# A change to a kernel

A Trainium2 kernel in raw Bass. Each change is traced through the code before it is run; then its result is given, and at the end why.

## The inputs

From the reference program:

~~~python
kernel_name = 'mk_prb_d1_jaxref_r4_48e697'
_drawn_inputs = setup_inputs
def setup_inputs(seed: int=0):
    np.random.seed(seed)
    _w = jnp.asarray
    def _L0_attn_setup():
        import jax, jax.numpy as jnp
        import numpy as np
        B, N, D = (4, 1024, 256)
        H, F = (16, 128)
        HD = D // H
        key = jax.random.key(seed)
        k1, k2, k3, k4, k5 = jax.random.split(key, 5)
        x = jax.random.normal(k1, (B, N, D), dtype=jnp.float32)
        W_qkv = jax.random.normal(k2, (3 * D, D), dtype=jnp.float32) * np.sqrt(2.0 / D)
        proj = jax.random.normal(k3, (H, HD, F), dtype=jnp.float32) / np.sqrt(HD)
        W_out = jax.random.normal(k4, (D, D), dtype=jnp.float32) * np.sqrt(2.0 / D)
        b_out = jnp.zeros((D,), dtype=jnp.float32)
        return {'x': x, 'W_qkv': W_qkv, 'proj': proj, 'W_out': W_out, 'b_out': b_out}
    _L0_attn_in = _L0_attn_setup()
    def _L0_ffn_setup():
        import jax, jax.numpy as jnp
        import numpy as np
        from jax import lax
        D = 256
        H = 1024
        E = 8
        TOPK = 2
        key = jax.random.key(seed)
        ks = jax.random.split(key, 7)
        s = 0.02
        return {'x': jax.random.normal(ks[0], (2, 512, D), dtype=jnp.float32), 'W1': jax.random.normal(ks[1], (E, D, H), dtype=jnp.float32) * s, 'b1': jnp.zeros((E, H), dtype=jnp.float32), 'W2': jax.random.normal(ks[2], (E, H, D), dtype=jnp.float32) * s, 'b2': jnp.zeros((E, D), dtype=jnp.float32), 'Wr': jax.random.normal(ks[3], (D, E), dtype=jnp.float32) * s, 'br': jnp.zeros((E,), dtype=jnp.float32)}
    _L0_ffn_in = _L0_ffn_setup()
    _d = {'L0_attn_x': _L0_attn_in['x'], 'L0_attn_W_qkv': _L0_attn_in['W_qkv'], 'L0_attn_proj': _L0_attn_in['proj'], 'L0_attn_W_out': _L0_attn_in['W_out'], 'L0_attn_b_out': _L0_attn_in['b_out'], 'L0_ffn_W1': _L0_ffn_in['W1'], 'L0_ffn_b1': _L0_ffn_in['b1'], 'L0_ffn_W2': _L0_ffn_in['W2'], 'L0_ffn_b2': _L0_ffn_in['b2'], 'L0_ffn_Wr': _L0_ffn_in['Wr'], 'L0_ffn_br': _L0_ffn_in['br']}
    _x0 = _d['L0_attn_x']
    _d['L0_attn_x'] = jax.random.normal(jax.random.fold_in(jax.random.key(seed), 1), (8, 512, 256), dtype=_x0.dtype)
    del _x0
    return _d
def setup_inputs(seed=0):
    import zlib
    import numpy as np
    out = dict(_drawn_inputs(seed))
    spreads = {'L0_attn_b_out': (0.0, 0.1),
     'L0_ffn_b1': (0.0, 0.319),
     'L0_ffn_b2': (0.0, 0.1),
     'L0_ffn_br': (0.0, 0.1)}
    factors = {'L0_attn_proj': 3.951}
    for name, (base, spread) in spreads.items():
        noise = np.random.default_rng([zlib.crc32(name.encode()), seed]).standard_normal(out[name].shape)
        drawn = base * np.exp(spread * noise) if base else spread * noise
        out[name] = jnp.asarray(drawn.astype(out[name].dtype))
    for name, factor in factors.items():
        out[name] = (out[name] * factor).astype(out[name].dtype)
    return out
~~~

## The kernel

This version passes the check below. Parts that the changes do not touch are left out, as marked.

~~~python
import concourse.bass as bass
from concourse import mybir
F32 = mybir.dt.float32
F32R = mybir.dt.float32r
BF16 = mybir.dt.bfloat16
I32 = mybir.dt.int32
U32 = mybir.dt.uint32
ACT = mybir.ActivationFunctionType
ALU = mybir.AluOpType
AX_X = mybir.AxisListType.X
P = 128
NB, NTOK, D = 8, 512, 256
TOKENS = NB * NTOK
HEADS, HD, FEAT = 16, 16, 128
KT = D // P
NT = NTOK // P
E, HID = 8, 1024
MT = HID // P
T = 384
SUB = T // P
CAP = TOKENS + T
TT = -(-TOKENS // T)
FAR = 65536.0
THIRD = 21846
ROWW = 272
W_COL, TOK_COL = D, D + E
SKIP = E * CAP
EPS = 1e-5
QKVR = 3 * D + E
PAIRS = HEADS // 2
# ... lines 31 to 37 stand in the diff
def constants():
    import numpy as np
    c = np.zeros((P, C_END), np.float32)
    p = np.arange(P)
    c[:, C_ID:C_ID + P] = np.eye(P)
    c[:, C_TRI:C_TRI + P] = p[:, None] < p[None, :]
    c[:, C_SLOT:C_SLOT + NT * E] = np.tile(np.arange(E) * CAP - SKIP, NT)
    c[:, C_TOK:C_TOK + NB * NT] = (NT * p[:, None, None] + NTOK * np.arange(NB)[:, None] + np.arange(NT)).reshape(P, -1)
    c[:, C_PAD:C_PAD + SUB] = p[:, None] + P * np.arange(SUB) + TOKENS
    c[:, C_EPS] = 1e-8 * DOWN * (p % 32 >= HD)
    c[:, C_T:C_T + TT] = np.arange(TT)
    c[:, C_LIM:C_LIM + E] = np.arange(E) * CAP - 2 * P
    c[:, C_OFF:C_OFF + E * TT] = (np.arange(E)[:, None] * CAP + T * np.arange(TT)).reshape(-1)
    return c
def build(nc, x, w_in, proj, w_out, b_out, experts, b1, b2, br, consts, out):
    xg = nc.dram_tensor("xg", (E * CAP, ROWW), F32, kind="Internal").ap()
    x_rows = x.rearrange("b (p t) d -> b p t d", p=P)
    out_rows = out[0:TOKENS, :].rearrange("(b p t) d -> b p t d", t=NT, p=P)
    place = [nc.sbuf_base + 63 & ~63]
    def sb_at(name, shape, dt, offset):
        return nc.alloc_sbuf_tensor_at(name, shape, dt, offset=offset)
    def sb(name, shape, dt):
        n = 2 if dt == BF16 else 4
        for s in shape[1:]:
            n *= s
        at = place[0]
        place[0] += (n + 63) // 64 * 64
        assert place[0] <= nc.sbuf_usable_end, (name, place[0])
        return sb_at(name, shape, dt, at)
    cst = sb("cst", [P, C_END], F32)
    ident = cst[:, C_ID:C_ID + P]
    tri = sb("tri", [P, P], BF16)
    ones = sb("ones", [P, P], BF16)
    minus = sb("minus", [P, P], F32R)
    zrows = sb("zrows", [P, ROWW], F32)
    b1T = sb("b1T", [P, E * MT], F32)
    b2bc = sb("b2bc", [P, E * D], F32)
    counts = sb("counts", [P, 8, 16], F32)
    counts_i = sb("counts_i", [P, 4, 16], I32)
    tile_nums = sb("tile_nums", [P, E, 3], I32)
    first_row = sb("first_row", [P, E * TT], I32)
    short = sb("short", [P, E * TT], F32)
    r_wt = place[0]
    WTh = sb("WTh", [P, KT, QKVR], F32R)
    WTl = sb("WTl", [P, KT, QKVR], F32R)
    r_wo = place[0]
    WOh = sb("WOh", [P, KT, D], F32R)
    WOl = sb("WOl", [P, KT, D], F32R)
    stacked_proj = sb("stacked_proj", [P, HEADS, FEAT], F32R)
    br_bc = sb("br_bc", [P, E], F32)
    bo_bc = sb("bo_bc", [P, D], F32)
    r_xin = place[0]
    xin = sb("xin", [P, NT, D], F32)
    xres = sb("xres", [P, NT, D], F32)
    xn = sb("xn", [P, NT, D], F32)
    rows = sb("rows", [P, NT, ROWW], F32)
    stats = sb("stats", [P, NT, 6], F32)
    mv = sb("mv", [P, NT, 2], F32)
# ... lines 96 to 102 stand in the diff
    msk = sb("msk", [P, NT, E], F32)
    mskb = sb("mskb", [P, NT, E], BF16)
    dlt = sb("dlt", [P, NT, E], F32)
    ex = sb("ex", [P, NT, E], F32)
    exm = sb("exm", [P, NT, E], F32)
    esum = sb("esum", [P, NT], F32)
    erec = sb("erec", [P, NT], F32)
    cum = sb("cum", [P, NT + 1, E], F32)
    cumb = sb("cumb", [P, NT, E], BF16)
    totb = sb("totb", [P, E], BF16)
    slotf = sb("slotf", [P, 2, NT * E], F32)
    slots = sb("slots", [P, NT * E], U32)
    tie = sb("tie", [P, NT], BF16)
    ordered = slotf[:, 0, :].rearrange("p (n e) -> p n e", n=NT)
    tied, tied_i = counts[0:1, 7, 0:1], counts_i[0:1, 3, 15:16]
    e_ring = sb("e_ring", [P, 4, 512], F32)
    kv_sb = sb("kv_sb", [P, 512], F32)
    st_w = sb("st_w", [P, HEADS, 32], F32)
    rec = sb("rec", [P, NT, HEADS], F32)
    r_num = place[0]
    att_sb = sb("att_sb", [P, 4, 512], F32)
    at = sb("at", [P, NT, D], F32)
    ath = sb("ath", [P, 2, 512], F32R)
    atl = sb("atl", [P, 2, 512], F32R)
    o_sb = sb("o_sb", [P, NT, D], F32)
    r_qp = place[0]
    qp = sb("qp", [P, HEADS, 512], F32)
    r_kp = place[0]
    kp = sb("kp", [P, 2, 2048], F32)
    vext = sb("vext", [P, NT, HEADS, 32], F32)
    kdh = sb("kdh", [P, 2, 512], F32R)
    kdl = sb("kdl", [P, 2, 512], F32R)
    r_xt = place[0]
    xTh = sb("xTh", [P, KT, 512], F32R)
    xTl = sb("xTl", [P, KT, 512], F32R)
# ... lines 138 to 143 left out
    win = sb_at("win", [P, KT, QKVR], F32, r_qp)
    wout = sb_at("wout", [P, KT, D], F32, r_qp + 6208)
    praw = sb_at("praw", [P, HEADS, FEAT], F32, r_qp + 8256)
    phi = sb_at("phi", [P, HEADS, FEAT], F32R, r_qp + 16448)
# ... lines 148 to 151 left out
    gxh = sb_at("gxh", [P, KT, T], F32R, r_xt)
    gxl = sb_at("gxl", [P, KT, T], F32R, r_xt + 3 * KB)
    grow = sb_at("grow", [P, SUB, ROWW], F32, r_xin)
    gblk = sb_at("gblk", [P, T // 32, KT, 32], F32, r_xin)
    gtok = sb_at("gtok", [P, SUB, E + 8], F32, r_xin + 3 * KB)
    gx32 = sb_at("gx32", [P, T // 32, KT, 32], F32, r_xin + 8 * KB)
# ... lines 158 to 172 left out
        return nc.alloc_psum_tensor(name, [P, 512], F32)
    F = [bank(f"F{i}") for i in range(4)]
    WK = [bank(f"WK{i}") for i in range(2)]
    NUM, DEN = bank("NUM"), bank("DEN")
    T_BANK = [WK[0], NUM]
    QK_BANK = [NUM, WK[0], WK[1], WK[0]]
    V_BANK = [WK[1], NUM, DEN, NUM]
    KV, STATE, POS = DEN, WK[0], DEN
    ATT_BANK = [NUM, WK[0], WK[1], DEN]
    TOK_BANK = [WK[1], DEN, WK[0], NUM]
    AT_BANK = [WK[0], WK[1]]
    PROJ_BANK = [WK[1], NUM]
    ATT_LAST = [NUM, DEN, WK[0], WK[1]]
    PROJ_LAST = [WK[1], WK[0]]
    COUNT = NUM
    Y_BANK = [NUM, DEN, WK[0]]
    sem = nc.alloc_semaphore
    s_cst = sem("s_cst")
    s_w = sem("s_w")
    s_br = sem("s_br")
    s_b1 = sem("s_b1")
    s_wo = sem("s_wo")
    s_zero = sem("s_zero")
    s_one = sem("s_one")
    s_ones = sem("s_ones")
    s_praw = sem("s_praw")
    s_warm = sem("s_warm")
    s_unit = sem("s_unit")
    s_wTh = sem("s_wTh")
    s_setup = sem("s_setup")
# ... lines 203 to 208 stand in the diff
    qk_full = sem("qk_full")
    v_full = sem("v_full")
    pos_full = sem("pos_full")
    pos_read = sem("pos_read")
    state_full = sem("state_full")
    proj_full = sem("proj_full")
    f_full = sem("f_full")
    exp_done = sem("exp_done")
    feat = sem("feat")
    kv_done = sem("kv_done")
    kv_rdy = sem("kv_rdy")
    state_rdy = sem("state_rdy")
    attn_done = sem("attn_done")
    att_rdy = sem("att_rdy")
    tok_full = sem("tok_full")
    rec_rdy = sem("rec_rdy")
    at_rdy = sem("at_rdy")
    at_full = sem("at_full")
    ath_rdy = sem("ath_rdy")
    atl_rdy = sem("atl_rdy")
    xth_rdy = sem("xth_rdy")
    xtl_rdy = sem("xtl_rdy")
    qkh_rdy = sem("qkh_rdy")
    qkl_rdy = sem("qkl_rdy")
    qkr_full = sem("qkr_full")
    atr_full = sem("atr_full")
    sk_ld = sem("sk_ld")
    sq_ld = sem("sq_ld")
    lraw_rdy = sem("lraw_rdy")
    v_rdy = sem("v_rdy")
# ... lines 239 to 244 left out
    sent_more = sem("sent_more")
    xres_rdy = sem("xres_rdy")
    o_rdy = sem("o_rdy")
    row_st = sem("row_st")
    tot_rdy = sem("tot_rdy")
    route_rdy = sem("route_rdy")
    step = sem("step")
    b2_ld = sem("b2_ld")
    pad_st = sem("pad_st")
    trash_st = sem("trash_st")
    cnt_rdy = sem("cnt_rdy")
    raw_ld = sem("raw_ld")
    wh_rdy = sem("wh_rdy")
    w1_rdy = sem("w1_rdy")
    w1_ld = sem("w1_ld")
    b1_rdy = sem("b1_rdy")
    w_rdy = sem("w_rdy")
    grow_ld = sem("grow_ld")
    grow_free = sem("grow_free")
    gx_full = sem("gx_full")
    gx_turned = sem("gx_turned")
    gxh_rdy = sem("gxh_rdy")
    gxl_rdy = sem("gxl_rdy")
    h_full = sem("h_full")
    gelu = sem("gelu")
    hh_rdy = sem("hh_rdy")
    hl_rdy = sem("hl_rdy")
    y_full = sem("y_full")
    ytmp_rdy = sem("ytmp_rdy")
    y_rdy = sem("y_rdy")
    added = sem("added")
# ... lines 276 to 283 stand in the diff
    ROWS_INC = 16 * 5
    STACK_INC = 16 * 12
    SENT_INC = 16 * NT * 2
    MORE_INC = 16 * NT * (E - 2)
    def tile_of(e, t):
        return nc.s_assert_within(t + e * TT, 0, E * TT - 1,
                                  skip_runtime_bounds_check_because="an expert has at most TT tiles")
    def wait(eng, s, n):
        if not isinstance(n, int) or n > 0:
            eng.wait_ge(s, n)
    def place_of(pair):
        return 2 * (pair % 4) + pair // 4
    def stack(eng, dst, src, parts, done):
        for turn in range(len(parts)):
            for r in range(4):
                part = parts[(r + turn) % len(parts)]
                eng.dma_start(dst[32 * part:32 * part + 32, place_of(r):place_of(r) + 2, :].bitcast(F32),
                              src[32 * r:32 * r + 32, :, :].bitcast(F32)).then_inc(done, 16)
    def load_raw_on(eng):
        def load_raw(e):
            eng.dma_start(wraw[:, 0:2048], experts[e][:, 0:2048]).then_inc(raw_ld, 16)
            eng.dma_start(wraw[:, 2048:4096], experts[e][:, 2048:4096]).then_inc(raw_ld, 16)
        return load_raw
    block_ctx = nc.Block()
# ... lines 308 to 314 stand in the diff
        sp.dma_start(praw[SROWS - 1:SROWS, :, :], proj[SROWS - 1:SROWS]).then_inc(s_praw, 16)
        sp.dma_start(wout[:, :, :], w_out).then_inc(s_wo, 16)
        sp.dma_start(br_bc[:, :], br.partition_broadcast(P)).then_inc(s_br, 16)
        sp.wait_ge(s_one, 1)
        for stacked in (Sk, Sq):
            sp.dma_start(stacked[96:97, :, :].bitcast(F32),
                         atl[0:1, 0:1, :].bitcast(F32).to_broadcast([1, PAIRS, 512])).then_inc(s_ones, 16)
        sp.dma_start(b1T[:, :], b1).then_inc(s_b1, 16)
        sp.dma_start(bo_bc[:, :], b_out.partition_broadcast(P)).then_inc(xres_ld, 16)
        def load_x(b):
            wait(sp, xn_rdy, b)
            sp.dma_start(xin[:, :, :], x_rows[b]).then_inc(x_ld, 16)
        def load_xres(b):
            sp.wait_ge(o_rdy, 2 * b + 2)
            sp.dma_start(xres[:, :, :], x_rows[b]).then_inc(xres_ld, 16)
        def stack_k(b):
            sp.wait_ge(qkh_rdy, 4 * b + 2)
            wait(sp, f_full, 32 * b - 16)
            stack(sp, Sk, kdh, (0, 2), sk_ld)
            sp.wait_ge(qkl_rdy, 4 * b + 2)
            stack(sp, Sk, kdl, (1,), sk_ld)
        def stack_q(b):
            sp.wait_ge(qkh_rdy, 4 * b + 4)
            wait(sp, f_full, 32 * b)
            stack(sp, Sq, qdh, (0, 2), sq_ld)
            sp.wait_ge(qkl_rdy, 4 * b + 4)
            stack(sp, Sq, qdl, (1,), sq_ld)
        def store_o(b):
            sp.wait_ge(o_rdy, 2 * b + 4)
            sp.dma_start(out_rows[b], o_sb[:, :, :]).then_inc(row_st, 16)
        load_x(1)
# ... lines 346 to 371 left out
        def load_first_rows():
            sp.wait_ge(grow_free, 1)
            for s in range(SUB):
                for k in range(KT):
                    sp.dma_start(grow[:, s, k * P:(k + 1) * P].rearrange("p (i a) -> p i a", a=32),
                                 xg[s * P:(s + 1) * P, 0:D].rearrange("p (i k a) -> k p i a", k=KT, a=32)[k]).then_inc(grow_ld, 16)
# ... lines 378 to 424 left out
    def _(pe):
# ... lines 426 to 429 left out
        def tokens_T(b, k, bank=None):
            if k == 0:
                pe.wait_ge(xn_rdy, b + 1)
            for n in range(NT):
                last = nc.tensor.transpose((bank or T_BANK[k])[:, n * P:(n + 1) * P],
                                           xn[:, n, k * P:(k + 1) * P], ident)
            last.then_inc(xT_full, 1)
        def qk_group(b, i):
# ... lines 438 to 440 left out
            for k in range(KT):
                last = mm3(QK_BANK[i][:, :], WTh[:, k, col:col + P], WTl[:, k, col:col + P],
                           xTh[:, k, :], xTl[:, k, :], k == 0, k == KT - 1)
# ... lines 444 to 448 left out
        def v_logits(b, n):
            tok = slice(n * P, (n + 1) * P)
            for k in range(KT):
                last = mm3(V_BANK[n][:, 0:D + E], xTh[:, k, tok], xTl[:, k, tok],
                           WTh[:, k, 2 * D:QKVR], WTl[:, k, 2 * D:QKVR], k == 0, k == KT - 1)
# ... lines 454 to 460 left out
        def unit(b, u):
            wait(pe, feat, 32 * b + u - 3)
            if u < 16:
# ... lines 464 to 466 left out
                for s in range(2):
                    pr = 2 * c + s
                    last = nc.tensor.matmul(F[c][:, s * D:(s + 1) * D], Sk[0:SROWS, place_of(pr), n * P:(n + 1) * P],
                                            stacked_proj[0:SROWS, 2 * pr:2 * pr + 2, :], start=True, stop=True)
            else:
# ... lines 472 to 474 left out
                last = nc.tensor.matmul(F[h % 4][:, :], stacked_proj[0:SROWS, h, :], Sq[0:SROWS, place_of(h // 2), :],
# ... lines 476 to 485 left out
        def state_T(b):
            for c in range(4):
                last = nc.tensor.transpose(STATE[:, c * P:(c + 1) * P], kv_sb[:, c * P:(c + 1) * P], ident)
# ... lines 489 to 497 left out
        def to_tokens(b, n):
            if n == 0:
                pe.wait_ge(att_rdy, 4 * b + 4)
            for c in range(4):
                last = nc.tensor.transpose(TOK_BANK[n][:, c * P:(c + 1) * P], att_sb[:, c, n * P:(n + 1) * P], ident)
            last.then_inc(tok_full, 1)
        def to_heads(b, g):
            if g == 0:
                pe.wait_ge(at_rdy, 4 * b + 4)
            for n in range(NT):
                last = nc.tensor.matmul(AT_BANK[g][:, n * P:(n + 1) * P], at[:, n, g * P:(g + 1) * P], ident,
# ... lines 509 to 523 left out
        def first_rows_T():
            pe.wait_ge(grow_ld, FIRST_ROWS_INC)
            for k in range(KT):
                for s in range(SUB):
                    last = nc.tensor.transpose(WK[k][:, s * P:(s + 1) * P],
                                               grow[:, s, k * P:(k + 1) * P], ident)
            last.then_inc(gx_full, 1)
        def iteration(b, first=False):
            for u in range(32):
# ... lines 533 to 539 left out
                if u == 2:
                    if not first:
                        pe.wait_ge(att_rdy, 4 * b - 2)
                    tokens_T(b + 1, 0)
# ... lines 544 to 547 left out
                    tokens_T(b + 1, 1)
# ... lines 549 to 629 left out
        def final_iteration(b):
            for u in range(32):
# ... lines 632 to 656 left out
                    pe.wait_ge(pos_read, b + 2)
                    to_tokens(b - 1, 3)
                if u == 8:
                    pe.wait_ge(at_rdy, 4 * b - 2)
                    kv(b, 0)
                if u == 10:
                    to_heads(b - 1, 0)
                    to_heads(b - 1, 1)
                if u == 11:
                    kv(b, 1)
                if u == 12:
                    heads_rest(b - 1, 0)
                    heads_rest(b - 1, 1)
                if u == 14:
                    project(b - 1, 0)
                    project(b - 1, 1)
                if u == 15:
                    kv(b, 2)
                if u == 19:
                    kv(b, 3)
                if u == 22:
                    pe.wait_ge(kv_rdy, b + 1)
                    state_T(b)
                if u == 24:
                    pe.wait_ge(state_rdy, b + 1)
                    pe.wait_ge(o_rdy, 2 * b + 2)
                    attend(b, 0, ATT_LAST)
                if u == 27:
                    first_rows_T()
                if u == 28:
                    attend(b, 1, ATT_LAST)
# ... lines 688 to 693 stand in the diff
                                        start=first, stop=last)
            pe.wait_ge(xth_rdy, 1)
            for i in range(2):
                term(i, 0, WTh, xTh, first=True)
            pe.wait_ge(s_setup, 1)
            for i in range(2):
                term(i, 0, WTl, xTh)
            pe.wait_ge(xth_rdy, 2)
            for i in range(2):
                term(i, 1, WTh, xTh)
                term(i, 1, WTl, xTh)
            pe.wait_ge(xtl_rdy, 1)
            for i in range(2):
                term(i, 0, WTh, xTl)
            pe.wait_ge(xtl_rdy, 2)
            for i in range(2):
                term(i, 1, WTh, xTl, last=True).then_inc(qk_full, 1)
        pe.wait_ge(s_warm, 1)
        for _ in range(WARM):
# ... lines 713 to 720 stand in the diff
        pe.wait_ge(s_setup, 3)
        v_logits(0, 0)
        qk_rest(0, 1)
        pe.wait_ge(qkl_rdy, 1)
        v_logits(0, 1)
        v_logits(0, 2)
        pe.wait_ge(v_rdy, 2)
        v_logits(0, 3)
        pe.wait_ge(v_rdy, 1)
        qk_group(0, 2)
        qk_rest(0, 2)
        pe.wait_ge(qkl_rdy, 2)
        qk_group(0, 3)
        pe.wait_ge(v_rdy, NT)
        prefix(0)
        qk_rest(0, 3)
        pe.wait_ge(qkl_rdy, 4)
        pe.wait_ge(s_ones, 32)
        pe.wait_ge(s_stack, 1)
        iteration(0, first=True)
        with pe.Fori(1, NB - 1) as b:
            iteration(b)
        final_iteration(NB - 1)
        def ffn1(g, w, m, n=SUB):
            w1 = [t[w][:, 0:2048].rearrange("p (k h) -> p k h", k=KT) for t in (wh, wl)]
            hid = slice(m * P, (m + 1) * P)
            pe.wait_ge(gelu, MT * g + m + 1)
            for k in range(KT):
                last = mm3(F[m % 4][:, 0:n * P], w1[0][:, k, hid], w1[1][:, k, hid],
                           gxh[:, k, 0:n * P], gxl[:, k, 0:n * P], k == 0, k == KT - 1)
# ... lines 751 to 824 left out
    def _(act):
# ... lines 826 to 829 left out
        def projections_hi():
            act.wait_ge(s_praw, 32)
            A(phi[64:96, :, :], praw[64:96, :, :], ACT.Copy, scale=DOWN).then_inc(s_wTh, 1)
# ... lines 833 to 835 left out
        def tokens_hi(b, k, bank=None):
            act.wait_ge(xT_full, 2 * b + k + 1)
# ... lines 838 to 857 left out
        def exp(b, u):
            f = 32 * b + u
            act.wait_ge(f_full, f + 1)
            A(e_ring[:, u % 4, :], F[u % 4][:, :], ACT.Exp, bias=EXP_BIAS, scale=1.0 / DOWN).then_inc(exp_done, 1)
# ... lines 862 to 878 left out
        def first_rows_hi():
            act.wait_ge(gx_full, 1)
            for k in range(KT):
                A(gxh[:, k, :], WK[k][:, 0:T], ACT.Copy).then_inc(gxh_rdy, 1)
        def rows_hi(g):
            act.wait_ge(gx_turned, g)
            for k in range(KT):
# ... lines 886 to 963 left out
        A(minus[:, :], ident, ACT.Copy, scale=-1.0).then_inc(s_minus, 1)
        for k in range(KT):
            tokens_hi(0, k, F[k])
# ... lines 967 to 972 left out
        act.wait_ge(s_zero, 1)
# ... lines 974 to 985 left out
        def hidden(g, w, q):
            act.wait_ge(hl_rdy, 4 * g + q + 1)
            for m in (2 * q, 2 * q + 1):
                act.wait_ge(h_full, MT * g + m + 1)
                A(h32[:, m, :], F[m % 4][:, 0:T], ACT.Gelu, bias=b1c[:, w, m:m + 1]).then_inc(gelu, 1)
# ... lines 991 to 1034 left out
            raw_after(2)
        def first_tile_of(i):
            return act.value_load(counts_i[0:1, 1, bass.ds(i, 1)], min_val=0, max_val=E * TT)
        def expert(e, w, first, next_weights=True, request=None):
            tile(first, e, w, next_weights)
            end = first_tile_of(e + 1)
            if request is not None:
                raw_after(request)
            with act.If(first + 1 < end):
                with act.Fori(first + 1, end) as g:
                    tile(g, e, w)
            return end
        with act.Fori(0, E // 2 - 2) as i:
            end = expert(2 * i + 1, 1, first_tile_of(2 * i + 1), request=2 * i + 3)
            expert(2 * i + 2, 0, end, request=2 * i + 4)
        end = expert(E - 3, 1, first_tile_of(E - 3), request=E - 1)
        end = expert(E - 2, 0, end)
        expert(E - 1, 1, end, next_weights=False)
    @block.vector
    def _(dve):
        V = nc.vector
        chain = [0, 0]
        def link(ins):
            ins.then_inc(step, 1)
            chain[1] += 1
        def join():
            dve.wait_ge(step, chain[0] + chain[1])
        def f32(t):
            return t.bitcast(F32)
        V.memset(cum[:, :, :], 0.0)
        link(V.memset(zrows[:, :], 0.0))
# ... lines 1066 to 1072 stand in the diff
            V.tensor_tensor(WTl[:, :, lo:hi], win[:, :, lo:hi], f32(WTh[:, :, lo:hi]), ALU.subtract).then_inc(s_setup, 1)
        def order_and_pad():
            dve.wait_ge(s_cst, 16)
            V.tensor_copy(tri[:, :], cst[:, C_TRI:C_TRI + P])
            V.memset(zrows[:, TOK_COL:TOK_COL + 1], FAR)
        def stack_projections():
            dve.wait_ge(s_praw, 32)
            V.tensor_scalar(stacked_proj[0:64, :, :], praw[0:64, :, :], DOWN, None, ALU.mult)
        def stack_projections_lo():
            dve.wait_ge(s_wTh, 2)
            dve.wait_ge(s_unit, 1)
            V.scalar_tensor_tensor(stacked_proj[64:SROWS, :, :], praw[64:SROWS, :, :], DOWN, f32(phi[64:SROWS, :, :]),
                                   ALU.mult, ALU.subtract).then_inc(s_stack, 1)
        def weights_out_lo():
            dve.wait_ge(s_wTh, 3)
            V.tensor_tensor(WOl[:, :, :], wout[:, :, :], f32(WOh[:, :, :]), ALU.subtract)
        def norm_stats(b, lo, hi):
            dve.wait_ge(x_ld, 16 * b + 16)
            for n in range(lo, hi):
                last = V.bn_stats(stats[:, n, :], xin[:, n, :])
            link(last)
        def norm_var(b):
            for n in range(NT):
# ... lines 1096 to 1122 stand in the diff
            dve.wait_ge(xth_rdy, 2 * b + k + 1)
            V.tensor_tensor(xTl[:, k, :], (bank or T_BANK[k])[:, :], f32(xTh[:, k, :]), ALU.subtract).then_inc(xtl_rdy, 1)
        def route_top(b):
            dve.wait_ge(lraw_rdy, NT * b + NT)
            link(V.tensor_tensor(lg[:, :, :], lraw[:, :, :], br_bc[:, :].unsqueeze(1).to_broadcast([P, NT, E]), ALU.add))
            join()
            V.tensor_copy(cum[:, 0, :], cum[:, NT, :])
            for n in range(NT):
                last = V.max(top8[:, n, :], lg[:, n, :])
            link(last)
        def route_mask(b):
            join()
            V.tensor_tensor(dlt[:, :, :], lg[:, :, :], top8[:, :, 0:1].to_broadcast([P, NT, E]), ALU.subtract).then_inc(dlt_rdy, 1)
            link(V.tensor_tensor(msk[:, :, :], lg[:, :, :], top8[:, :, 1:2].to_broadcast([P, NT, E]), ALU.is_ge))
            join()
            V.tensor_copy(mskb[:, :, :], msk[:, :, :])
            V.tensor_tensor(tie[:, :], top8[:, :, 2], top8[:, :, 1], ALU.is_ge)
        def route_count(b):
            for n in range(NT):
                link(V.tensor_tensor(cum[:, n + 1, :], cum[:, n, :], msk[:, n, :], ALU.add))
                join()
            V.tensor_copy(cumb[:, :, :], cum[:, 0:NT, :]).then_inc(mask_rdy, 1)
        def route_weights(b):
            dve.wait_ge(ex_rdy, b + 1)
            link(V.tensor_tensor(exm[:, :, :], ex[:, :, :], msk[:, :, :], ALU.mult))
            join()
            link(V.tensor_reduce(esum[:, :], exm[:, :, :], AX_X, ALU.add))
            join()
            link(V.reciprocal(erec[:, :], esum[:, :]))
        def numbers_of(b):
            dve.wait_ge(pos_full, b + 1)
            V.tensor_tensor(slotf[:, 0, :], POS[:, 0:NT * E], cst[:, C_SLOT:C_SLOT + NT * E], ALU.add)
            V.tensor_reduce(tied, POS[0:1, NT * E:NT * E + NT], AX_X, ALU.add).then_inc(pos_read, 1)
            dve.wait_ge(pos_read, b + 1)
            join()
            link(V.scalar_tensor_tensor(slotf[:, 1, :], slotf[:, 0, :], -1.0, msk[:, :, :].rearrange("p n e -> p (n e)"),
                                        ALU.mult, ALU.mult))
        def slots_of(b):
            wait(dve, sent, SENT_INC * b)
            V.tensor_tensor(rows[:, :, W_COL:W_COL + E], exm[:, :, :],
                            erec[:, :].unsqueeze(2).to_broadcast([P, NT, E]), ALU.mult)
# ... lines 1164 to 1167 left out
            link(last)
            V.tensor_copy(rows[:, :, TOK_COL], cst[:, bass.ds(C_TOK + NT * b, NT)])
            join()
            V.tensor_scalar(slots[:, :], slotf[:, 0, :], -1.0, float(SKIP),
                            ALU.mult, ALU.add).then_inc(slot_rdy, 1)
        def features(b, u):
# ... lines 1174 to 1185 left out
            V.scalar_tensor_tensor(dst, F[u % 4][:, :], DOWN, e_ring[:, u % 4, :], ALU.max, ALU.min).then_inc(feat, 1)
# ... lines 1187 to 1190 left out
        def products(b, n):
            dve.wait_ge(rec_rdy, NT * b + n + 1)
            heads = TOK_BANK[n][:, :].rearrange("p (h c) -> p h c", c=32)
            V.tensor_tensor(at[:, n, :].rearrange("p (h d) -> p h d", d=HD), heads[:, :, 0:HD],
                            rec[:, n, :].unsqueeze(2).to_broadcast([P, HEADS, HD]), ALU.mult).then_inc(at_rdy, 1)
        def residual(b, i, banks=PROJ_BANK):
# ... lines 1197 to 1200 left out
            V.tensor_tensor(o_sb[:, 2 * i:2 * i + 2, :], banks[i][:, :].rearrange("p (n d) -> p n d", d=D),
                            xres[:, 2 * i:2 * i + 2, :], ALU.add).then_inc(o_rdy, 1)
        def first_rows_lo():
            for k in range(KT):
# ... lines 1205 to 1214 left out
        def rows_lo(g):
            for k in range(KT):
                dve.wait_ge(gxh_rdy, KT * g + k + 1)
# ... lines 1218 to 1223 left out
        def iteration(b, first=False, ahead=True):
            for u in range(32):
                if u == 0:
                    norm_rows(b + 1, 0, 4)
# ... lines 1228 to 1233 left out
                if ahead:
                    if u == 16:
                        norm_stats(b + 2, 0, 2)
                    if u == 17:
                        norm_stats(b + 2, 2, 4)
# ... lines 1239 to 1241 left out
                    for i in STEPS_AT.get(u, ()):
# ... lines 1243 to 1331 left out
        def row_counts():
# ... lines 1333 to 1336 left out
            link(V.tensor_scalar(counts_i[:, 1, 0:E], cnt, float(P - 1), None, ALU.add))
        def blocks_1():
            join()
            link(V.tensor_scalar(counts_i[:, 2, 0:E], counts_i[:, 1, 0:E], P.bit_length() - 1, None, ALU.logical_shift_right))
        def blocks_2():
            join()
            link(V.tensor_scalar(blocks_, counts_i[:, 2, 0:E], 2.0, None, ALU.max))
        def blocks_3():
            join()
            V.scalar_tensor_tensor(limit_, blocks_, float(P), cst[:, C_LIM:C_LIM + E], ALU.mult, ALU.add)
            link(V.tensor_scalar(counts_i[:, 1, 0:E], blocks_, 2.0, float(THIRD), ALU.add, ALU.mult))
        def blocks_4():
            join()
            link(V.tensor_scalar(counts_i[:, 2, 0:E], counts_i[:, 1, 0:E], 16, None, ALU.logical_shift_right))
            V.tensor_tensor(first_row[:, :].rearrange("p (e t) -> p e t", e=E), cst[:, C_OFF:C_OFF + E * TT].rearrange("p (e t) -> p e t", e=E),
                            limit_.unsqueeze(2).to_broadcast([P, E, TT]), ALU.min)
        def blocks_5():
            join()
            link(V.tensor_copy(tiles_, counts_i[:, 2, 0:E]))
        def first_tiles_of(e):
            join()
            if e == 1:
                V.scalar_tensor_tensor(full_, tiles_, -2.0, blocks_, ALU.mult, ALU.add)
            link(V.tensor_tensor(first_[:, e:e + 1], first_[:, e - 1:e], tiles_[:, e - 1:e], ALU.add))
        def short_blocks():
            join()
            V.tensor_tensor(short[:, :].rearrange("p (e t) -> p e t", e=E),
                            cst[:, C_T:C_T + TT].unsqueeze(1).to_broadcast([P, E, TT]),
                            full_.unsqueeze(2).to_broadcast([P, E, TT]), ALU.is_ge)
            link(V.tensor_tensor(limit_, first_[:, 0:E], full_, ALU.add))
        def tile_table():
            join()
            V.tensor_scalar(short[:, :], short[:, :], cst[:, C_PAD + SUB - 1:C_PAD + SUB], None, ALU.mult)
            V.tensor_copy(tile_nums[:, :, 0], first_[:, 0:E])
            V.tensor_scalar(tile_nums[:, :, 1], limit_, 1.0, None, ALU.max)
# ... lines 1372 to 1383 stand in the diff
            tokens_lo(0, k, F[k])
        weights_qkv_lo(0, D)
        weights_qkv_lo(2 * D, QKVR)
        stack_projections()
        stack_projections_lo()
        norm_stats(1, 0, NT)
        join()
        norm_var(1)
        for i in range(NORM_STEPS):
            norm_step(1, i)
        dve.wait_ge(s_br, 16)
        route_top(0)
        route_mask(0)
        route_count(0)
        route_weights(0)
        numbers_of(0)
        dve.wait_ge(s_zero, 2)
        slots_of(0)
        before = chain[1]
        chain[:] = before, 0
        iteration(0, first=True)
        batch_steps = chain[1]
        with dve.Fori(1, NB - 2) as b:
            chain[:] = before + b * batch_steps, 0
            iteration(b)
        assert chain[1] == batch_steps
        chain[:] = before + (NB - 2) * batch_steps, 0
        iteration(NB - 2, ahead=False)
        final_iteration(NB - 1)
        def hidden_lo(g, q):
            dve.wait_ge(hh_rdy, 4 * g + q + 1)
# ... lines 1415 to 1424 left out
        def biases(g, e):
            for s in range(SUB):
                last = V.tensor_scalar(ytmp[:, s, :], b2bc[:, bass.ds(e * D, D)], wcur[:, s, :], None, ALU.mult)
            last.then_inc(ytmp_rdy, 1)
            dve.wait_ge(ytmp_rdy, g + 1)
        def outputs(g, e, s):
            dve.wait_ge(y_full, SUB + SUB * g + s + 1)
            V.scalar_tensor_tensor(ysb[:, s, :], Y_BANK[s][:, 0:D], wcur[:, s, :], ytmp[:, s, :],
                                   ALU.mult, ALU.add).then_inc(y_rdy, 1)
# ... lines 1434 to 1473 left out
        outputs(0, 0, 2)
        weights_lo(1, 1, 3)
        def first_tile(e, w, next_weights=True):
            first = dve.value_load(counts_i[0:1, 1, bass.ds(e, 1)], min_val=0, max_val=E * TT)
            tile(first, e, 0, w, next_weights)
        def other_tiles(e, w):
            first = dve.value_load(counts_i[0:1, 1, bass.ds(e, 1)], min_val=0, max_val=E * TT)
            end = dve.value_load(counts_i[0:1, 1, bass.ds(e + 1, 1)], min_val=1, max_val=E * TT)
            with dve.If(first + 1 < end):
                with dve.Fori(first + 1, end) as g:
                    tile(g, e, g - first, w)
        with dve.Fori(0, E // 2 - 1) as i:
            other_tiles(2 * i, 0)
            first_tile(2 * i + 1, 1)
            other_tiles(2 * i + 1, 1)
            first_tile(2 * i + 2, 0)
        other_tiles(E - 2, 0)
        first_tile(E - 1, 1, next_weights=False)
        other_tiles(E - 1, 1)
    @block.gpsimd
    def _(pool):
        last_row = pool.to_reg(E * CAP - 1)
        last_token = pool.to_reg(TOKENS + T - 1)
        batches = pool.alloc_register("batches")
        pool.reg_mov(batches, 1)
        more_sent = pool.alloc_register("more_sent")
        pool.reg_mov(more_sent, MORE_INC)
        copies = pool.alloc_register("copies")
        pool.reg_mov(copies, 1)
        turn = pool.alloc_register("turn")
# ... lines 1504 to 1509 stand in the diff
                                    bo_bc[:, :].unsqueeze(1).to_broadcast([P, NT, D]), ALU.add).then_inc(xres_rdy, 1)
        def copy_rows(b):
            wait(pool, sent, SENT_INC * b)
            pool.wait_ge(xn_rdy, copies)
            pool.reg_add(copies, copies, 1)
            nc.gpsimd.tensor_copy(rows[:, :, 0:D], xn[:, :, :]).then_inc(rows_rdy, 1)
        def send(b):
            def send_block(n, r, done):
                k = n * E + r
                pool.indirect_dma_start(xg, bass.IndirectOffsetOnAxis(slots[:, k:k + 1], 0), rows[:, n, :], None,
                                        bounds_check=last_row, oob_is_err=False).then_inc(done, 16)
            pool.wait_ge(rows_rdy, b + 1)
            pool.wait_ge(slot_rdy, batches)
            pool.reg_add(batches, batches, 1)
            more = pool.value_load(tied_i, min_val=0, max_val=NTOK)
            with pool.If(more > 0):
                for n in range(NT):
                    for r in range(2, E):
                        send_block(n, r, sent_more)
                pool.wait_ge(sent_more, more_sent)
                pool.reg_add(more_sent, more_sent, MORE_INC)
            for n in range(NT):
                for r in range(2):
                    if isinstance(b, int):
                        pool.wait_ge(f_full, 32 * b + 1 + TURN * (2 * n + r))
                    else:
                        pool.wait_ge(f_full, turn)
# ... lines 1537 to 1542 stand in the diff
        with pool.Fori(1, NB - 1) as b:
            send(b)
            add_bias(b - 1)
            copy_rows(b + 1)
        def split_weights(c):
            if c == 0:
                pool.wait_ge(w1_ld, 16)
                pool.wait_ge(kv_done, NT * NB)
            if c == PIECES // 2:
                pool.wait_ge(raw_ld, 16)
            cols = slice(c * PIECE, (c + 1) * PIECE)
            nc.gpsimd.tensor_copy(wh[0][:, cols], wraw[:, cols]).then_inc(wh_rdy, 1)
            pool.wait_ge(wh_rdy, c + 1)
            last = nc.gpsimd.tensor_tensor(wl[0][:, cols], wraw[:, cols], wh[0][:, cols].bitcast(F32), ALU.subtract)
            if c == PIECES // 2 - 1:
                last.then_inc(w1_rdy, 1)
            if c == PIECES - 1:
                last.then_inc(w_rdy, 1)
        send(NB - 1)
        add_bias(NB - 2)
        for c in range(PIECES):
            split_weights(c)
        add_bias(NB - 1)
        pool.wait_ge(route_rdy, 1)
        total = pool.value_load(counts_i[0:1, 1, E:E + 1], min_val=E, max_val=E * TT)
        pool.wait_ge(row_st, 16 * NB)
        pool.wait_ge(trash_st, 16)
        pool.sem_inc(sums, SUB)
        parts = pool.alloc_register("parts")
        pool.reg_mov(parts, SUB + 1)
        def add():
            for s in range(SUB):
                pool.wait_ge(y_rdy, parts)
                pool.reg_add(parts, parts, 1)
                pool.indirect_dma_start(out, bass.IndirectOffsetOnAxis(icur[:, s, :], 0), ysb[:, s, :], None,
                                        bounds_check=last_token, compute_op=ALU.add).then_inc(added, 16)
        add()
        with pool.Fori(1, total) as g:
            pool.wait_ge(added, 16 * SUB * g)
            pool.sem_inc(sums, SUB)
            add()
    block_ctx.__exit__(None, None, None)
def laid_out(x, W_qkv, proj, W_out, b_out, W1, b1, W2, b2, Wr, br):
# ... lines 1586 to 1588 left out
    stacked = np.zeros((SROWS, HEADS, FEAT), np.float32)
# ... lines 1590 to 1593 left out
    stacked[SROWS - 1] = 1.0
    def by_squares(m):
        return m.reshape(4, KT, 32, m.shape[-1]).transpose(0, 2, 1, 3)
# ... lines 1597 to 1615 left out
~~~

## The check

Each version is built for the chip and then run in the instruction-level simulator with its race detector on. The run must end, and the outputs must be finite and agree with the reference within bounds. A version can fail by a data race, a semaphore race, a deadlock, NaN or inf, wrong values, a read of memory that it has not written, or a refusal by the build. The simulator fills memory that was never written with NaN and refuses most reads of bytes that still belong to an earlier tile.

## Change 1, to the kernel above

~~~diff
--- before.py
+++ after.py
@@ -31,7 +31,7 @@
 DOWN = 2.0 ** -16
 EXP_BIAS = -1.0 - 16 * 0.6931471805599453
 SROWS = 97
-WARM = 28
+WARM = 24
 C_ID, C_TRI, C_SLOT, C_TOK, C_PAD, C_EPS = 0, 128, 256, 288, 320, 323
 C_T, C_LIM, C_OFF = 324, 336, 344
 C_END = C_OFF + E * TT
@@ -96,7 +96,6 @@
     var = sb("var", [P, NT], F32)
     rs = sb("rs", [P, 2, NT], F32)
     rtmp = sb("rtmp", [P, 2, NT], F32)
-    rbits = sb("rbits", [P, NT], I32)
     lraw = sb("lraw", [P, NT, E], F32)
     lg = sb("lg", [P, NT, E], F32)
     top8 = sb("top8", [P, NT, 8], F32)
@@ -203,6 +202,8 @@
     s_stack = sem("s_stack")
     s_minus = sem("s_minus")
     x_ld = sem("x_ld")
+    x_half = sem("x_half")
+    xn_first = sem("xn_first")
     xres_ld = sem("xres_ld")
     xn_rdy = sem("xn_rdy")
     xT_full = sem("xT_full")
@@ -276,8 +277,8 @@
     sums = sem("sums")
     all_added = sem("all_added")
     gx_cur = sem("gx_cur")
-    NORM_STEPS = 12
-    STEPS_AT = {19: (0, 1, 2), 21: (3,), 23: (4, 5, 6), 24: (7,), 25: (8,), 26: (9, 10), 29: (11,)}
+    NORM_STEPS, CUBE = 9, 0.375
+    STEPS_AT = {19: (0, 1), 21: (2,), 23: (3, 4), 24: (5,), 25: (6,), 26: (7,), 29: (8,)}
     PIECES, PIECE = 4, 1024
     TURN = 2
     FIRST_ROWS_INC = 16 * 7
@@ -308,7 +309,8 @@
     block = block_ctx.__enter__()
     @block.sync
     def _(sp):
-        sp.dma_start(xin[:, :, :], x_rows[0]).then_inc(x_ld, 16)
+        sp.dma_start(xin[:, 0:2, :], x_rows[0][:, 0:2, :]).then_inc(x_half, 16)
+        sp.dma_start(xin[:, 2:4, :], x_rows[0][:, 2:4, :]).then_inc(x_ld, 16)
         sp.dma_start(win[:, :, :], w_in).then_inc(s_w, 16)
         sp.dma_start(cst[:, :], consts).then_inc(s_cst, 16)
         sp.dma_start(praw[0:SROWS - 1, :, :], proj[0:SROWS - 1]).then_inc(s_praw, 16)
@@ -688,6 +690,13 @@
                 if u == 31:
                     pe.wait_ge(gxl_rdy, 1)
                     attend(b, 2, ATT_LAST)
+        def first_tokens_T():
+            for n in range(NT):
+                pe.wait_ge(xn_first, n + 1) if n < NT - 1 else pe.wait_ge(xn_rdy, 1)
+                for k in range(KT):
+                    last = nc.tensor.transpose(F[k][:, n * P:(n + 1) * P], xn[:, n, k * P:(k + 1) * P], ident)
+                    if n == NT - 1:
+                        last.then_inc(xT_full, 1)
         def first_k_groups():
             def term(i, k, w, t, first=False, last=False):
                 return nc.tensor.matmul(QK_BANK[i][:, :], w[:, k, D + i * P:D + i * P + P], t[:, k, :],
@@ -713,8 +722,7 @@
             nc.tensor.matmul(DEN[:, :], ones[:, :], ones[:, :].unsqueeze(1).to_broadcast([P, NT, P]),
                              start=True, stop=True)
         pe.wait_ge(s_cst, 16)
-        for k in range(KT):
-            tokens_T(0, k, F[k])
+        first_tokens_T()
         first_k_groups()
         pe.wait_ge(s_minus, 1)
         qk_rest(0, 0)
@@ -1066,7 +1074,6 @@
         V.memset(ones[:, :], 1.0).then_inc(s_warm, 1)
         V.memset(counts[:, :, :], 0.0)
         V.memset(atl[0:1, 0, :].bitcast(F32), 1.0).then_inc(s_one, 1)
-        V.memset(phi[96:SROWS, :, :].bitcast(F32), 0.0).then_inc(s_unit, 1)
         join()
         def weights_qkv_lo(lo, hi):
             dve.wait_ge(s_wTh, 1)
@@ -1096,27 +1103,35 @@
                 last = V.bn_aggr(mv[:, n, :], stats[:, n, :])
             link(last)
         def norm_step(b, i):
-            y, z = rs[:, (i // 3 - 1) % 2, :], rs[:, i // 3 % 2, :]
+            seed, cubic, root = rs[:, 1, :], rs[:, 0, :], rs[:, 1, :]
             join()
             if i == 0:
                 link(V.tensor_scalar(var[:, :], mv[:, :, 1], EPS, None, ALU.add))
             elif i == 1:
-                link(V.tensor_scalar(rbits[:, :], var[:, :].bitcast(I32), 1, None, ALU.logical_shift_right))
+                link(V.tensor_scalar(seed.bitcast(I32), var[:, :].bitcast(I32), -0.5, float(0x5F3759DF), ALU.mult, ALU.add))
             elif i == 2:
-                link(V.tensor_scalar(rs[:, 0, :].bitcast(I32), rbits[:, :], -1.0, float(0x5F3759DF), ALU.mult, ALU.add))
-            elif i % 3 == 0:
-                link(V.tensor_tensor(rtmp[:, 0, :], y, y, ALU.mult))
-            elif i % 3 == 1:
-                link(V.scalar_tensor_tensor(rtmp[:, 1, :], rtmp[:, 0, :], -0.5, var[:, :], ALU.mult, ALU.mult))
+                link(V.tensor_tensor(rtmp[:, 0, :], seed, seed, ALU.mult))
+            elif i == 3:
+                link(V.tensor_tensor(rtmp[:, 1, :], rtmp[:, 0, :], var[:, :], ALU.mult))
+            elif i == 4:
+                link(V.scalar_tensor_tensor(rtmp[:, 0, :], rtmp[:, 1, :], -10.0 / 3.0, rtmp[:, 1, :], ALU.add, ALU.mult))
+            elif i == 5:
+                link(V.scalar_tensor_tensor(cubic, rtmp[:, 0, :], 5.0, seed, ALU.add, ALU.mult))
+            elif i == 6:
+                link(V.tensor_tensor(rtmp[:, 0, :], cubic, cubic, ALU.mult))
+            elif i == 7:
+                link(V.scalar_tensor_tensor(rtmp[:, 1, :], rtmp[:, 0, :], -0.5 * CUBE ** 3, var[:, :], ALU.mult, ALU.mult))
             else:
-                link(V.scalar_tensor_tensor(z, rtmp[:, 1, :], 1.5, y, ALU.add, ALU.mult))
-        def norm_rows(b, lo, hi):
+                link(V.scalar_tensor_tensor(root, rtmp[:, 1, :], 1.5 * CUBE, cubic, ALU.add, ALU.mult))
+        def norm_rows(b, lo, hi, in_blocks=False):
             if lo == 0:
                 join()
                 wait(dve, rows_rdy, b)
             for n in range(lo, hi):
                 last = V.tensor_scalar(xn[:, n, :], xin[:, n, :], mv[:, n, 0:1], rs[:, 1, n:n + 1],
                                        ALU.subtract, ALU.mult)
+                if in_blocks and n < NT - 1:
+                    last.then_inc(xn_first, 1)
             if hi == NT:
                 last.then_inc(xn_rdy, 1)
         def tokens_lo(b, k, bank=None):
@@ -1372,12 +1387,15 @@
             V.tensor_copy(tile_nums[:, :, 2], first_[:, 1:E + 1])
             V.tensor_copy(counts_i[:, 1, 0:E + 1], first_[:, 0:E + 1]).then_inc(route_rdy, 1)
         dve.sem_inc(o_rdy, 2)
-        norm_stats(0, 0, NT)
+        dve.wait_ge(x_half, 16)
+        for n in range(2):
+            V.bn_stats(stats[:, n, :], xin[:, n, :])
+        norm_stats(0, 2, NT)
         join()
         norm_var(0)
         for i in range(NORM_STEPS):
             norm_step(0, i)
-        norm_rows(0, 0, NT)
+        norm_rows(0, 0, NT, in_blocks=True)
         weights_qkv_lo(D, 2 * D)
         order_and_pad()
         for k in range(KT):
@@ -1504,6 +1522,8 @@
         pool.reg_mov(turn, 33)
         nc.gpsimd.memset(vext[:, :, :, HD:32], 1.0).then_inc(s_zero, 1)
         nc.gpsimd.memset(rows[:, :, TOK_COL:ROWW], 0.0).then_inc(s_zero, 1)
+        pool.wait_ge(s_zero, 2)
+        nc.gpsimd.memset(phi[96:SROWS, :, :].bitcast(F32), 0.0).then_inc(s_unit, 1)
         def add_bias(b):
             pool.wait_ge(xres_ld, 16 * b + 32)
             nc.gpsimd.tensor_tensor(xres[:, :, :], xres[:, :, :],
@@ -1537,6 +1557,7 @@
                         pool.reg_add(turn, turn, TURN if n + r < NT else 32 - TURN * (2 * NT - 1))
                     send_block(n, r, sent)
         pool.wait_ge(qkh_rdy, 2)
+        pool.wait_ge(s_unit, 1)
         copy_rows(0)
         send(0)
         copy_rows(1)
~~~

### Trace

1. Hunks in order.
- `WARM` 28 to 24: fewer warm-up matmuls into `DEN`.
- `rbits` removed: later `sb` tensors move down 64 bytes.
- New semaphores `x_half`, `xn_first`.
- `NORM_STEPS` 9, `CUBE`, new `STEPS_AT`.
- SP: the first `xin` load is split; blocks 0:2 on `x_half`, 2:4 on `x_ld`.
- PE: `first_tokens_T` writes `F[0]`, `F[1]`, reads `xn`, waits on `xn_first`, `xn_rdy`, increments `xT_full`; it replaces `tokens_T(0, k, F[k])`.
- DVE: the `phi[96:97]` memset and its `s_unit` increment leave.
- `norm_step` rewritten on `rs`, `rtmp`, `var`; `norm_rows` gains `in_blocks`.
- DVE prologue: a wait on `x_half`, two unlinked `bn_stats`, then `norm_stats(0, 2, NT)`.
- Pool: a wait on `s_zero >= 2`, the `phi` memset with `s_unit`, and a wait on `s_unit` before `copy_rows(0)`.

2. Split load. `x_ld` still gets 16 for batch 0 and 16 per `load_x`, so `16 * b + 16` holds: 16 for batch 0, 32 for batch 1, 128 for batch 7. `load_x(1)` waits on `xn_rdy >= 1`, so it is never in flight with the first half-load. `x_half` has one DMA and one wait at 16. Blocks 0, 1 are read after `x_half`, blocks 2, 3 after `x_ld`. Can `load_x(1)` overwrite blocks 0:2 early? `xn_rdy` fires on block 3's `tensor_scalar`, issued after both waits and after the DVE's other reads of `xin`. The Trainium skill's page "PSUM — Partial Sum Buffer" gives the VectorE queue as strict FIFO, so those reads are over by then.

3. Unlinked `bn_stats`. `stats[:, 0:2]` is read by `bn_aggr` in `norm_var(0)`. `norm_stats(0, 2, 4)` links its last instruction, and `join()` precedes `norm_var`. A semaphore wait on a later instruction of the same FIFO engine stands between write and read. The chain count gains nothing here, since no `link` was added.

4. Chain counts. `link` and `join` count through `chain`, and `batch_steps` is taken from `iteration(0)`. `STEPS_AT` lists 0 to 8 once each, in rising order: nine steps, matching `NORM_STEPS`. Each `norm_step` begins with `join()` and links exactly one instruction. The loop at lines 1239 to 1243 is left out; no printed `link` depends on `u`, and the `assert` compares two iterations built from the same table.

5. Seed arithmetic. The input is read as int32 and converted to fp32; -0.5 × bits + 0x5F3759DF is written as int32. For `var` = 1.0, bits = 0x3F800000 = 1065353216; the result is 1597463007 − 532676608 = 1064786399 = 0x3F7759DF, about 0.966. Spacing of fp32 near 1e9 is 64 to 128, a relative error near 1e-5 in the seed, small beside its 3.5 % error. Both ALU ops are arithmetic and the value fits int32.

6. Refinement. With t = seed² · var, step 4 gives t² − 10t/3, and step 5 gives `cubic` = (t² − 10t/3 + 5) · seed. Multiplying by 0.375 gives seed · (15/8 − 10t/8 + 3t²/8), the third-order step. Call that y1 = C · `cubic`. Step 7 gives −0.5 C³ · cubic² · var; step 8 gives (1.5 C − 0.5 C³ cubic² var) · cubic = y1 (1.5 − 0.5 y1² var), a Newton step. Numbers for `var` = 1: t = 0.9335, polynomial 0.8714 − 3.1117 + 5 = 2.7597, y1 = 0.375 × 2.7597 × 0.9662 = 0.9999. With e = 1 − t up to 0.07, the error after the cubic step is 5e³/16, about 1e-4; Newton leaves 1.5 × 1e-8, under fp32 rounding. Accuracy is kept.

7. Aliasing. `seed` and `root` are both `rs[:, 1, :]`. The seed is last read in step 5; `root` is written in step 8, three joins later. `rtmp[:, 0, :]` is written in steps 2, 4, 6 and read in 3, 5, 7, each behind a `join()`. No instruction reads its own output region. Does the new seed write into `rs[:, 1]` overtake `norm_rows`? In iteration b, `norm_rows(b + 1)` reads it at u = 0 and step 1 writes at u = 19, after several joins on later instructions. In the prologue, `norm_rows(0)` is followed by `norm_stats(1, 0, NT)` and its `join()`. `norm_rows` opens with `join()` when `lo == 0`, which covers step 8. All operands start at partition 0.

8. `first_tokens_T`. `xn_first` reaches 1, 2, 3 on blocks 0, 1, 2; block 3 carries only `xn_rdy`, one increment per instruction. PE waits 1, 2, 3, then `xn_rdy >= 1`, each before reading that block. `xT_full` goes to 1 on (n = 3, k = 0), the last write to `F[0]`, and to 2 on (3, 1), the last write to `F[1]`. `tokens_hi(0, k, F[k])` waits for `k + 1`. While ACT reads `F[0]`, PE may write `F[1]`, a different bank. The Trainium skill's page "TensorE: Matmul & The Clock Gate" states that matmuls end in program order, so the earlier writes are done. Interleaving two banks is harmless: each transpose overwrites its own 128 columns and nothing accumulates. `xT_full` totals 2, so later waits `2 * b + k + 1` stand.

9. Moved `phi` memset. `phi` lies at `r_qp + 16448`; `praw` spans 8256 to 16448, so they do not overlap. GpSimd on SBUF with an fp32 view, one partition starting at 96, the start of a quadrant, is a legal operand. ACT writes `phi[64:96]`, disjoint partitions. The reader `stack_projections_lo` keeps `dve.wait_ge(s_unit, 1)`. The later reuse of those bytes as `qp` comes from DVE after that same wait. `s_unit` has one increment and two waits at 1, both unambiguous. `WOh` and others are untouched.

10. `s_zero`. Pool's two memsets each add 1, and the new wait at 2 needs both, so it cannot hang. Does `act.wait_ge(s_zero, 1)` change? Its incrementers and their order are as before; the third memset increments `s_unit` only. If lines left out also increment `s_zero`, they are not printed. `pool.wait_ge(s_unit, 1)` waits on Pool's own earlier instruction and forms no cycle.

11. Removed DVE memset. It carried no wait. The `join()` after it waits on the linked `zrows` memset, unchanged. `atl`'s memset keeps `s_one`.

12. Layout and warm-up. The regions `r_xin`, `r_qp`, `r_xt` are computed from `place`. Overlays at `r_xin` do not move while tensors after `rtmp` shift by 64 bytes. `gx32` ends at 8192 + 3072 = 11264, inside `xn` (to 12288), so it is unaffected. Overlays in lines 158 to 172 are left out. `WARM` feeds no semaphore count in the printed lines.

13. Weighing. No printed line yields a race, a stuck wait, an unwritten read or a numerical loss. The riskiest new access is ACT's read of `F[0]` while PE still writes `F[1]`, closed by `last.then_inc(xT_full, 1)` under `n == NT - 1`. Next is the `phi` row, closed by `dve.wait_ge(s_unit, 1)`. The remaining doubt lies in the overlays left out and in the unlinked `bn_stats`. The forecast is a pass.

Verdict before the run: it passes the check (chance of passing: 82 in 100).

### Result

The version passed the check. It also gave the right result on a Trainium2 chip.

## Why change 1 passed

A near version failed with a data race:

~~~text
RaceCondition: Serialization hazard (Pool instruction with Q7 core 6 writing SBUF partitions 96-111 then Pool instruction with Q7 core 0 writing SBUF partitions 96-111): the earlier instruction is Pool instruction #6 and engine Pool is only synchronized with Pool instructions through #4 when the current instruction issues; two Q7 cores both reading, or both writing, the same 16 SBUF partitions at the same time can corrupt data and hang the Pool engine (seen on trn2 hardware). Make the Pool engine wait for the earlier instruction's completion before it issues the current one.
Earlier instruction:
[cut]
~~~

From that version to this one:

~~~diff
--- before.py
+++ after.py
@@ -1523,4 +1523,5 @@
         nc.gpsimd.memset(vext[:, :, :, HD:32], 1.0).then_inc(s_zero, 1)
         nc.gpsimd.memset(rows[:, :, TOK_COL:ROWW], 0.0).then_inc(s_zero, 1)
+        pool.wait_ge(s_zero, 2)
         nc.gpsimd.memset(phi[96:SROWS, :, :].bitcast(F32), 0.0).then_inc(s_unit, 1)
         def add_bias(b):
@@ -1557,4 +1558,5 @@
                     send_block(n, r, sent)
         pool.wait_ge(qkh_rdy, 2)
+        pool.wait_ge(s_unit, 1)
         copy_rows(0)
         send(0)
~~~

The weak place is the moved `phi[96:SROWS, :, :]` memset, now a Pool neighbour of full-partition Pool writes. The rule comes from the message: two Q7 cores writing the same 16 SBUF partitions at once can corrupt data and hang Pool, so the later instruction must wait for the earlier one to complete. It concerns partitions, not bytes; `rows`, `vext` and `phi` do not overlap.

The Trainium skill's page "GPSIMD Engine Reference" states that consecutive Pool instructions are no barrier between cores. The message has core 0 writing partitions 96-111 in the later instruction, likely the `phi` memset starting at partition 96. On trn2 this has been seen to corrupt data and hang the engine, as the message says; the near version was not run on a chip.

The earlier instruction, #6, is likely the `vext` or `rows` memset; its text is cut. `pool.wait_ge(s_zero, 2)` holds the `phi` memset until both complete. `pool.wait_ge(s_unit, 1)` closes the mirrored pair, the `phi` memset against the `tensor_copy` in `copy_rows(0)`; a version lacking only that wait is not run. In the original kernel the memset ran on VectorE, and the printed Pool writes span all 128 partitions, so each group keeps one core.

The trace in hindsight. The pass was forecast without the real risk being seen. Step 9 tested the `phi` memset for byte overlap, legality, its reader, the later reuse of its bytes and the count of `s_unit`, but not against the Pool writes around it. Step 10 tested `pool.wait_ge(s_zero, 2)` and `pool.wait_ge(s_unit, 1)` only for hangs, not for what they order. Step 13 ranked `F[0]` first.

Step 9's "two waits at 1" is right: `s_unit` is waited on once on DVE and once on Pool in the printed lines. Step 7's "No instruction reads its own output region" holds for `norm_step`. The recounts in steps 5, 6 and 12 stand. Step 4 is false in "no printed `link` depends on `u`": the printed `norm_stats` calls under `u == 16` and `u == 17` each link, and `STEPS_AT.get(u, ())` picks steps by `u`. Each pass of the `Fori` runs the same 32 values of `u`, so its conclusion is not upset.

Steps 4, 10 and 12 rested on left-out lines. The pass settles the overlay and unlinked `bn_stats` doubts for these inputs.

To carry over. When a write to a partial partition range that starts above 0 moves onto GpSimd, check that it waits on the completion of the Pool writes before it and that the next Pool write waits on it, even where the bytes are disjoint.
